# A change to a kernel

A Trainium2 kernel in Tile for eight cores. Each change is traced through the code before it is run; then its result is given, and at the end why.

## The inputs

From the reference program:

~~~python
kernel_name = 'mk_prb_d1_jaxref_r8_3ff0d7'
~~~

The reference program's inputs, by name, type and shape, before any split over the cores:

~~~text
L0_attn_x: bfloat16 [2, 1024, 128]
L0_attn_Wq: bfloat16 [128, 128]
L0_attn_bq: bfloat16 [128]
L0_attn_Wk: bfloat16 [128, 32]
L0_attn_bk: bfloat16 [32]
L0_attn_Wv: bfloat16 [128, 32]
L0_attn_bv: bfloat16 [32]
L0_attn_Wo: bfloat16 [128, 128]
L0_attn_bo: bfloat16 [128]
L0_ffn_Wg: bfloat16 [8, 128]
L0_ffn_W1: bfloat16 [8, 256, 128]
L0_ffn_b1: bfloat16 [8, 256]
L0_ffn_W2: bfloat16 [8, 256, 128]
L0_ffn_b2: bfloat16 [8, 256]
L0_ffn_W3: bfloat16 [8, 128, 256]
L0_ffn_b3: bfloat16 [8, 128]
~~~

## The kernel

This version passes the check below.

~~~python
import math
import numpy as np
import concourse.bass as bass
import concourse.tile as tile
from concourse import mybir
from concourse.libnrt import (
    PhysicalAddress,
    get_dma_mask_from_physical,
    logical_to_physical_core_id,
)
BF = mybir.dt.bfloat16
F32 = mybir.dt.float32
F16 = mybir.dt.float16
U32 = mybir.dt.uint32
AF = mybir.ActivationFunctionType
OP = mybir.AluOpType
EPS = 1e-5
BIG = -30000.0
def input_shard_spec():
    return {"L0_attn_x": ("core_a", None, None)}
def _bf(a):
    import ml_dtypes
    return np.ascontiguousarray(a).astype(ml_dtypes.bfloat16)
def _constants():
    ident = np.eye(128, dtype=np.float32)
    permq = np.zeros((128, 4, 4, 32), np.float32)
    permk = np.zeros((128, 4, 32), np.float32)
    for g in range(4):
        for d in range(8):
            for j in range(4):
                col = (4 * g + j) * 8
                for s, src in enumerate((d, d ^ 1, d, d ^ 1)):
                    permq[col + src, j, g, s * 8 + d] = 1.0
            for s, src in enumerate((d, d, d ^ 1, d ^ 1)):
                permk[g * 8 + src, g, s * 8 + d] = 1.0
    imask = np.zeros((4, 32, 4, 32), np.float32)
    for n in range(32):
        imask[:, n, :, n] = 1.0
    blob = np.concatenate(
        [
            ident,
            permq.reshape(128, 512),
            permk.reshape(128, 128),
            imask.reshape(128, 128),
            np.tile(np.arange(8, dtype=np.float32)[None], (128, 1)),
        ],
        axis=1,
    )
    maskt = np.zeros((4, 4, 32, 128), np.float32)
    for c in range(4):
        for n in range(32):
            for p in range(128):
                if p > 4 * n + c:
                    maskt[c, :, n, p] = BIG
    maskt = maskt.reshape(4, 128, 128)
    freq = np.exp(-(np.arange(0, 8, 2, dtype=np.float32) / 8) * np.log(np.float32(10000.0))).astype(np.float32)
    def tables(pos, kind):
        ang = pos[None, :].astype(np.float32) * freq[:, None]
        cos, sin = np.cos(ang), np.sin(ang)
        out = np.zeros((4, 4, 8, len(pos)), np.float32)
        for s in range(4):
            rot = (s % 2 == 1) if kind == "q" else (s >= 2)
            for d in range(8):
                if rot:
                    out[:, s, d] = (-sin if d % 2 == 0 else sin)[d // 2]
                else:
                    out[:, s, d] = cos[d // 2]
        return out.reshape(128, len(pos))
    csk = tables(np.arange(1024), "k").astype(np.float16)
    csq = np.stack([tables(np.arange(256) * 4 + c, "q") for c in range(4)]).astype(np.float16)
    return _bf(blob), _bf(maskt), csk, csq
def kernel(tc: tile.TileContext, ins: dict, outs: list) -> None:
    nc = tc.nc
    A = lambda k: ins["L0_attn_" + k]
    Fn = lambda k: ins["L0_ffn_" + k]
    out = outs[0]
    blob_d, maskt_d, csk_d, csq_d = [nc.inline_tensor(a, name=f"kc{i}") for i, a in enumerate(_constants())]
    SC = 1.0 / math.sqrt(8.0)
    ET = mybir.EngineType
    with (
        tc.sbuf_pool(name="c", bufs=1) as cp,
        tc.sbuf_pool(name="p", bufs=3) as pp,
        tc.psum_pool(name="sc", bufs=3) as scp,
        tc.psum_pool(name="o", bufs=1) as op_,
        tc.psum_pool(name="y", bufs=1) as yp,
        tc.tile_pool(name="d", bufs=1, space=bass.MemoryType.DRAM) as dp,
    ):
        def T(shape, dt, name):
            return cp.tile(shape, dt, name=name)
        def S2(name, shape=(128, 2, 512), dt=F32):
            return scp.tile(list(shape), dt, name=name, tag="sc")
        def mm(o, lhsT, rhs, start, stop):
            nc.tensor.matmul(o, lhsT, rhs, start=start, stop=stop, skip_group_check=True)
        xq = T([128, 2, 128], BF, "xq")
        xk = T([128, 2, 4, 128], BF, "xk")
        blob = T([128, 904], BF, "blob")
        maskt = T([128, 128], BF, "maskt")
        csk = T([128, 1024], F16, "csk")
        csq = T([128, 256], F16, "csq")
        vec1 = T([128, 128], BF, "vec1")
        wq = T([128, 128], BF, "wq")
        wk = T([128, 32], BF, "wk")
        wv = T([128, 32], BF, "wv")
        wo = T([128, 128], BF, "wo")
        bcol = T([128, 2], BF, "bcol")
        rows = T([1, 160], BF, "rows")
        b3 = T([8, 128], BF, "b3")
        w1t = T([128, 1, 2048], BF, "w1t")
        w2t = T([128, 1, 2048], BF, "w2t")
        w3t = T([128, 2, 1024], BF, "w3t")
        wz = T([128, 512], BF, "wz")
        mhalf = T([128, 4], F32, "mhalf")
        ones = T([1, 128], BF, "ones")
        vaug = T([128, 8, 4, 9], BF, "vaug")
        gath = T([128, 2, 2, 512], BF, "gath")
        PD = {(i, gp): T([128, 8, 128], BF, f"PD{i}{gp}") for i in (1, 2, 3) for gp in range(2)}
        ident = blob[:, 0:128]
        permq = blob[:, 128:640]
        permk = blob[0:32, 640:768]
        imask = blob[:, 768:896]
        iota8 = blob[:, 896:904]
        with tc.manual_schedule(engines={ET.PE, ET.Activation, ET.DVE, ET.Pool, ET.SP}):
            nc.vector.memset(wz[:], 0.0)
            nc.vector.memset(vec1[:], 0.0)
            nc.vector.memset(ones[:], 1.0)
            nc.vector.memset(mhalf[:], -0.5)
            scr = T([1, 2], F32, "scr")
            nc.vector.memset(scr[:], 0.0)
            x4 = A("x")[0].rearrange("(t p r) d -> p t (r d)", t=2, p=128, r=4)
            nc.sync.dma_start(out=blob[:], in_=blob_d[:, :])
            c_ac = nc.scalar.partition_id() % 4
            nc.scalar.dma_start(out=xq[:], in_=x4[:, :, bass.ds(c_ac * 128, 128)])
            nc.sync.dma_start(out=xk[:, 0].rearrange("p r d -> p (r d)"), in_=x4[:, 0, :])
            nc.gpsimd.dma_start(out=wk[:], in_=A("Wk")[:, :])
            nc.sync.dma_start(out=wq[:], in_=A("Wq")[:, :])
            nc.sync.dma_start_transpose(out=w1t[:], in_=Fn("W1")[:, :, :].rearrange("e f h -> (e f) h"))
            nc.scalar.activation(scr[:, 0:1], scr[:, 1:2], AF.Silu)
            nc.gpsimd.dma_start(out=vec1[0:16, :], in_=Fn("b1")[:, :].rearrange("e (f p) -> (e f) p", p=128))
            nc.gpsimd.dma_start(out=vec1[16:32, :], in_=Fn("b2")[:, :].rearrange("e (f p) -> (e f) p", p=128))
            nc.gpsimd.dma_start(out=vec1[32:40, :], in_=Fn("Wg")[:, :])
            nc.scalar.dma_start(out=csq[:], in_=csq_d[bass.ds(c_ac, 1), :, :].rearrange("o p n -> p (o n)"))
            nc.scalar.dma_start(out=xk[:, 1].rearrange("p r d -> p (r d)"), in_=x4[:, 1, :])
            nc.gpsimd.dma_start(out=bcol[:, 0:1], in_=A("bq")[:].rearrange("(d o) -> d o", o=1))
            nc.gpsimd.dma_start(out=bcol[0:32, 1:2], in_=A("bk")[:].rearrange("(d o) -> d o", o=1))
            nc.scalar.dma_start(out=csk[:], in_=csk_d[:, :])
            nc.scalar.dma_start(out=maskt[:], in_=maskt_d[bass.ds(c_ac, 1), :, :].rearrange("o p n -> p (o n)"))
            nc.gpsimd.dma_start(out=wv[:], in_=A("Wv")[:, :])
            nc.sync.dma_start_transpose(out=w2t[:], in_=Fn("W2")[:, :, :].rearrange("e f h -> (e f) h"))
            nc.sync.dma_start_transpose(out=w3t[:], in_=Fn("W3")[:, :, :].rearrange("e h f -> (e h) f"))
            nc.sync.dma_start(out=rows[:, 32:160], in_=A("bo")[:].rearrange("(o d) -> o d", o=1))
            nc.sync.dma_start(out=wo[:], in_=A("Wo")[:, :])
            nc.sync.dma_start(out=b3[:], in_=Fn("b3")[:, :])
            OB = op_.tile([128, 512], F32, name="OB")
            Y = yp.tile([128, 512], F32, name="Y")
            y = Y[:, 0:256].rearrange("p (t n) -> p t n", t=2)
            def warm(n):
                for _ in range(n):
                    mm(OB[:], wz[:, 0:128], wz[:], True, True)
            def fill(n):
                for _ in range(n):
                    mm(OB[:, 288:512], wz[:, 0:128], wz[:, 0:224], False, False)
            warm(9)
            def ln_stats(x, n, name):
                st = T([128, n, 6], F32, name + "st")
                mv = T([128, n, 2], F32, name + "mv")
                rs = T([128, n], F32, name + "rs")
                for i in range(n):
                    nc.vector.bn_stats(st[:, i, :], x[:, i, :])
                for i in range(n):
                    nc.vector.bn_aggr(mv[:, i, :], st[:, i, :])
                ve = T([128, n], F32, name + "ve")
                nc.vector.tensor_scalar(ve[:], mv[:, :, 1], EPS, None, OP.add)
                nc.gpsimd.tensor_tensor(rs[:], ve[:], mhalf[:, 0:n], OP.pow)
                return mv, rs
            def ln_apply(dst, x, mv, rs, i):
                nc.vector.tensor_scalar(dst, x[:, i, :], mv[:, i, 0:1], rs[:, i : i + 1], OP.subtract, OP.mult)
            xqn = T([128, 2, 128], BF, "xqn")
            xqf = T([128, 2, 128], F32, "xqf")
            xql = T([128, 2, 128], BF, "xql")
            xkn = T([128, 2, 4, 128], BF, "xkn")
            qmv, qrs = ln_stats(xq, 2, "q")
            nc.gpsimd.dma_start(out=rows[:, 0:32], in_=A("bv")[:].rearrange("(o d) -> o d", o=1))
            kmv0, krs0 = ln_stats(xk[:, 0], 4, "k0")
            pw = S2("pw", (128, 2048), BF)
            nc.tensor.transpose(pw[:, 0:128], wq[:], ident)
            nc.tensor.transpose(pw[0:32, 128:256], wk[:], ident)
            warm(2)
            wT = T([128, 128], BF, "wT")
            wkT = T([32, 128], BF, "wkT")
            nc.scalar.copy(wT[:], pw[:, 0:128])
            nc.scalar.copy(wkT[:], pw[0:32, 128:256])
            pw2 = S2("pw2")
            mm(pw2[:, 0, :], wT[:], permq, True, True)
            mm(pw2[:, 1, 0:128], wkT[:], permk, True, True)
            warm(4)
            wqA = T([128, 512], BF, "wqA")
            wkA = T([128, 128], BF, "wkA")
            nc.scalar.copy(wqA[:], pw2[:, 0, :])
            nc.scalar.copy(wkA[:], pw2[:, 1, 0:128])
            for t in range(2):
                ln_apply(xqn[:, t, :], xq, qmv, qrs, t)
            pt = S2("pt", (128, 2048), BF)
            for t in range(2):
                nc.tensor.transpose(pt[:, t * 128 : t * 128 + 128], xqn[:, t, :], ident)
            warm(2)
            xqT = T([128, 256], BF, "xqT")
            nc.scalar.copy(xqT[:], pt[:, 0:256])
            sT = T([128, 8, 512], BF, "sT")
            hT = T([128, 8, 512], BF, "hT")
            h2 = T([128, 8, 512], BF, "h2")
            def expert_mm(o, e, w, first):
                for f in range(2):
                    mm(o[:, f * 256 : f * 256 + 256], w[:, 0, (2 * e + f) * 128 : (2 * e + f + 1) * 128], xqT[:], first and f == 0, f == 1)
            def gate(i):
                g = S2("g")
                for k in range(2):
                    e = 2 * i + k
                    mm(g[:, k, :], vec1[:], ident[:, 2 * e : 2 * e + 2].unsqueeze(2).broadcast_to([128, 2, 256]), True, False)
                    expert_mm(g[:, k, :], e, w1t, False)
                nc.scalar.activation(sT[:, 2 * i : 2 * i + 2, :], g[:], AF.Silu)
            qA = T([128, 4, 256], BF, "qA")
            kA = T([128, 1024], BF, "kA")
            xkT = T([128, 1024], BF, "xkT")
            def q_proj(t, pq):
                pq = pq.rearrange("p (j n) -> p j n", j=4)
                for j in range(4):
                    mm(pq[:, j, :], wqA[:, j * 128 : j * 128 + 128], xqT[:, t * 128 : t * 128 + 128], j == 0, False)
                for j in range(4):
                    mm(pq[:, j, :], permq[:, j * 128 : j * 128 + 128], bcol[:, 0:1].broadcast_to([128, 128]), False, j == 3)
                nc.vector.tensor_tensor(
                    qA[:, :, t * 128 : t * 128 + 128], pq,
                    csq[:, t * 128 : t * 128 + 128].unsqueeze(1).broadcast_to([128, 4, 128]), OP.mult,
                )
            def k_trans(t, pk):
                pk = pk.bitcast(BF).rearrange("p (r n) -> p r n", r=4)
                for r in range(4):
                    nc.tensor.transpose(pk[:, r, 0:128], xkn[:, t, r, :], ident)
                nc.vector.tensor_copy(
                    xkT[:, t * 512 : t * 512 + 512].rearrange("p (n r) -> p r n", r=4), pk[:, :, 0:128]
                )
            def k_proj(t, pk):
                sl = slice(t * 512, t * 512 + 512)
                mm(pk, permk, bcol[0:32, 1:2].broadcast_to([32, 512]), True, False)
                mm(pk, wkA[:], xkT[:, sl], False, True)
                nc.vector.tensor_tensor(kA[:, sl], pk, csk[:, sl], OP.mult)
            def v_proj(t, pv, start):
                pv = pv.rearrange("p (i g d) -> p i g d", i=4, g=4)
                mm(pv, ones[:], rows[:, 0:32].unsqueeze(1).broadcast_to([1, 4, 32]), start, False)
                for i in range(4):
                    mm(pv[:, i, :, :], xkT[:, (4 * t + i) * 128 : (4 * t + i + 1) * 128], wv[:], False, i == 3)
                nc.vector.tensor_copy(vaug[:, 4 * t : 4 * t + 4, :, 0:8], pv)
            for i in range(4):
                ln_apply(xkn[:, 0, i, :], xk[:, 0], kmv0, krs0, i)
            for t in range(2):
                ln_apply(xqf[:, t, :], xq, qmv, qrs, t)
            nc.gpsimd.tensor_tensor(xql[:], xqf[:], xqn[:], OP.subtract)
            gate(0)
            gate(1)
            kq = S2("kq")
            k_trans(0, kq[:, 0, :])
            q_proj(0, kq[:, 1, :])
            gate(2)
            kv = S2("kv")
            k_proj(0, kv[:, 0, :])
            v_proj(0, kv[:, 1, 0:128], True)
            gate(3)
            nc.vector.memset(vaug[:, :, :, 8:9], 1.0)
            for (i, gp), tl in PD.items():
                nc.gpsimd.memset(tl[:, :, 0 : 32 * i], 0.0)
            gout = T([128, 16], F32, "gout")
            top = T([128, 2, 8], F32, "top")
            tix = T([128, 2, 8], U32, "tix")
            tif = T([128, 2, 2], F32, "tif")
            ex = T([128, 2], F32, "ex")
            df = T([128, 2], F32, "df")
            wts = T([128, 2, 2], F32, "wts")
            comb = T([128, 2, 8], F32, "comb")
            cmb2 = T([128, 2, 8], F32, "cmb2")
            combb = T([128, 16], BF, "combb")
            xqTl = T([128, 256], BF, "xqTl")
            wgT = T([128, 8], BF, "wgT")
            b2T = T([128, 16], F32, "b2T")
            combT = T([8, 2, 128], BF, "combT")
            comb_d = dp.tile([8, 256], BF, name="comb_d")
            combB = T([128, 8, 256], BF, "combB")
            def route1(pl):
                pl = pl.bitcast(BF)
                for t in range(2):
                    nc.tensor.transpose(pl[:, t * 128 : t * 128 + 128], xql[:, t, :], ident)
                nc.tensor.transpose(pl[:, 256:384], vec1[:], ident)
                nc.vector.tensor_copy(xqTl[:], pl[:, 0:256])
                nc.vector.tensor_copy(wgT[:], pl[:, 288:296])
                nc.vector.tensor_copy(b2T[:], pl[:, 272:288])
            def route2():
                pg = OB[:, 288:304]
                for t in range(2):
                    for k, xx in enumerate((xqT, xqTl)):
                        mm(pg[:, 8 * t : 8 * t + 8], xx[:, t * 128 : t * 128 + 128], wgT[:], t == 0 and k == 0, t == 1 and k == 1)
                nc.vector.tensor_copy(gout[:], pg)
                for t in range(2):
                    nc.vector.max(top[:, t, :], gout[:, 8 * t : 8 * t + 8])
                    nc.vector.max_index(tix[:, t, :], top[:, t, :], gout[:, 8 * t : 8 * t + 8])
                nc.vector.tensor_copy(tif[:], tix[:, :, 0:2])
                nc.vector.tensor_tensor(df[:], top[:, :, 1], top[:, :, 0], OP.subtract)
                nc.scalar.activation(ex[:], df[:], AF.Exp)
            def route3():
                nc.vector.tensor_scalar(df[:], ex[:], 1.0, None, OP.add)
                nc.vector.reciprocal(wts[:, :, 0], df[:])
                nc.vector.tensor_tensor(wts[:, :, 1], wts[:, :, 0], ex[:], OP.mult)
                for t in range(2):
                    nc.vector.tensor_scalar(comb[:, t, :], iota8, tif[:, t, 0:1], wts[:, t, 0:1], OP.is_equal, OP.mult)
                    nc.vector.tensor_scalar(cmb2[:, t, :], iota8, tif[:, t, 1:2], wts[:, t, 1:2], OP.is_equal, OP.mult)
                nc.vector.tensor_tensor(combb[:].rearrange("p (t e) -> p t e", t=2), comb[:], cmb2[:], OP.add)
                for t in range(2):
                    mm(y[:, t, :], ones[:], rows[:, 32:160], t == 0, False)
                pc = Y[0:8, 256:512].rearrange("e (t n) -> e t n", t=2)
                for t in range(2):
                    mm(pc[:, t, :], combb[:, 8 * t : 8 * t + 8], ident, False, True)
                nc.vector.tensor_copy(combT[:], pc)
                nc.sync.dma_start(out=comb_d[:], in_=combT[:].rearrange("e t n -> e (t n)"))
                nc.sync.dma_start(out=combB[:].rearrange("p e n -> p (e n)"), in_=comb_d[:].rearrange("a b -> (a b)").partition_broadcast(128))
            def k_ln1():
                mv, rs = ln_stats(xk[:, 1], 4, "k1")
                for i in range(4):
                    ln_apply(xkn[:, 1, i, :], xk[:, 1], mv, rs, i)
            def value(i):
                v = S2("vv")
                for k in range(2):
                    expert_mm(v[:, k, :], 2 * i + k, w2t, True)
                for k in range(2):
                    e = 2 * i + k
                    for f in range(2):
                        fs = slice(f * 256, f * 256 + 256)
                        nc.vector.scalar_tensor_tensor(hT[:, e, fs], v[:, k, fs], b2T[:, 2 * e + f : 2 * e + f + 1], sT[:, e, fs], OP.add, OP.mult)
                    nc.gpsimd.tensor_tensor(
                        h2[:, e, :].rearrange("p (f n) -> p f n", f=2),
                        hT[:, e, :].rearrange("p (f n) -> p f n", f=2),
                        combB[:, e, :].unsqueeze(1).broadcast_to([128, 2, 256]),
                        OP.mult,
                    )
            def y_bias():
                for t in range(2):
                    mm(y[:, t, :], combT[:, t, :], b3[:], False, False)
            def down(e):
                for f in range(2):
                    for t in range(2):
                        mm(y[:, t, :], h2[:, e, f * 256 + t * 128 : f * 256 + t * 128 + 128], w3t[:, f, e * 128 : e * 128 + 128], False, False)
            O = OB[:, 0:288].rearrange("p (t h d) -> p t h d", t=2, h=16)
            at = T([128, 2, 16, 8], BF, "at")
            rc = T([128, 2, 16], F32, "rc")
            atT = T([128, 2, 128], BF, "atT")
            fin = T([128, 2, 128], BF, "fin")
            blocks = [(0, 0), (0, 1), (1, 0), (0, 2), (1, 1), (0, 3), (1, 2), (1, 5), (1, 3), (1, 6), (1, 4), (1, 7)]
            nb = len(blocks)
            def qk(i, gps):
                if i >= nb:
                    return
                t, kb = blocks[i]
                d = kb - 4 * t
                q0 = max(0, 32 * d)
                for gp in gps:
                    s = scores[(i, gp)] = S2("s", (128, 2, 4, 128))
                    for gl in range(2):
                        r = 32 * (2 * gp + gl)
                        mm(s[:, gl, :, q0:], kA[r : r + 32, kb * 128 : kb * 128 + 128], qA[r : r + 32, :, t * 128 + q0 : t * 128 + 128], True, d < 0)
                if d >= 0:
                    for gp in gps:
                        for gl in range(2):
                            r = 32 * (2 * gp + gl)
                            mm(scores[(i, gp)][:, gl, :, q0 : q0 + 32], maskt[r : r + 32, :], imask[r : r + 32, :].rearrange("p (j n) -> p j n", j=4), False, True)
            scores = {}
            def exp_(i, gp):
                t, kb = blocks[i]
                d = kb - 4 * t
                q0 = max(0, 32 * d)
                P = PD[(d, gp)] if d >= 1 else pp.tile([128, 8, 128], BF, name="P", tag="P")
                nc.scalar.activation(P[:, :, q0:], scores.pop((i, gp))[:].rearrange("p a b c -> p (a b) c")[:, :, q0:], AF.Exp, scale=SC)
                return P
            def pvm(i, gp, P):
                t, kb = blocks[i]
                for hl in range(8):
                    g = 2 * gp + hl // 4
                    mm(O[:, t, 8 * gp + hl, :], P[:, hl, :], vaug[:, kb, g, :], i == 0 and gp == 0 and hl == 0, kb == 7)
            def norm(t):
                nc.vector.reciprocal(rc[:, t, :], O[:, t, :, 8])
                nc.vector.tensor_tensor(at[:, t], O[:, t, :, 0:8], rc[:, t, :].unsqueeze(2).broadcast_to([128, 16, 8]), OP.mult)
            def proj_a(t):
                pa = S2("pa", (128, 2048), BF)
                nc.tensor.transpose(pa[:, 0:128], at[:, t].rearrange("p h d -> p (h d)"), ident)
                nc.vector.tensor_copy(atT[:, t, :], pa[:, 0:128])
            def proj_b(t):
                mm(y[:, t, :], atT[:, t, :], wo[:], False, True)
                nc.vector.tensor_tensor(fin[:, t, :], y[:, t, :], xq[:, t, :], OP.add)
            V = lambda i: (lambda: value(i))
            D = lambda e: (lambda: down(e))
            def k1_part():
                k1 = S2("k1")
                k_trans(1, k1[:, 0, :])
                k_proj(1, k1[:, 1, :])
                v_proj(1, OB[:, 304:432], False)
            q1 = S2("q1")
            q_proj(1, q1[:, 0, :])
            route1(q1[:, 1, :])
            qk(0, (0, 1))
            route2()
            extra = {
                0: (False, [route3, k_ln1], []),
                1: (True, [V(0)], []),
                2: (True, [k1_part], [y_bias]),
                3: (False, [], []),
                4: (True, [V(1)], [D(0), D(1)]),
                5: (False, [], []),
                6: (True, [V(2)], [lambda: norm(0), D(2), D(3)]),
                7: (False, [], []),
                8: (True, [V(3)], [D(4), D(5)]),
                9: (True, [lambda: proj_a(0)], []),
                10: (False, [D(6)], [D(7)]),
                11: (False, [], []),
            }
            for i in range(nb):
                P0 = exp_(i, 0)
                P1 = exp_(i, 1)
                split, xa, xb = extra[i]
                qk(i + 1, (0,) if split else (0, 1))
                pvm(i, 0, P0)
                for fn in xa:
                    fn()
                if split:
                    qk(i + 1, (1,))
                pvm(i, 1, P1)
                for fn in xb:
                    fn()
            norm(1)
            proj_a(1)
            for t in range(2):
                proj_b(t)
            nc.gpsimd.memset(gath[:], 0.0)
        with tc.collective(replica_groups=[list(range(8))], shared_outs=[gath[:]], sems=1) as cc:
            (recv,) = cc.sems
            for arm in tc.SwitchCoreId([mybir.EngineType.Pool], n=256):
                lg = arm.logical
                r0 = lg - lg % 8
                r = lg % 8
                node = arm.node_id_4
                phys = lambda k: logical_to_physical_core_id(k, node, trn_type="TRN2")
                p0 = PhysicalAddress.from_phys(phys(r0), node_id=node)
                for t in range(2):
                    cc.remote_dma(
                        gath[:, t, r // 4, (r % 4) * 128 : (r % 4) * 128 + 128], fin[:, t, :],
                        remote_sem=recv, pid=p0.pnc, routing_id=p0.rid,
                        dma_engine_mask=get_dma_mask_from_physical(arm.pa.phys, p0.phys),
                    )
                if r == 0:
                    n = sum(bin(get_dma_mask_from_physical(phys(r0 + k), p0.phys)).count("1") for k in range(8))
                    cc.wait_inc(recv, 2 * n, acquire=[gath[:]])
        for t in range(2):
            nc.sync.dma_start(
                out=out[:, 512 * t : 512 * t + 512, :].rearrange("b (p c) d -> p b (c d)", c=4),
                in_=gath[:, t, :, :],
            )
~~~

## The check

Each version is built for the chip and then run in the instruction-level simulator with its race detector on. The run must end, and the outputs must be finite and agree with the reference within bounds. A version can fail by a data race, a semaphore race, a deadlock, NaN or inf, wrong values, a read of memory that it has not written, or a refusal by the build. The simulator fills memory that was never written with NaN and refuses most reads of bytes that still belong to an earlier tile. Tile gives a tile its slot at its first write; tiles of one tag take their slots in the order in which the code first writes them, while other ready work may be reordered; a deadlock over slots is found when the kernel is built.

## Change 1, to the kernel above

~~~diff
--- before.py
+++ after.py
@@ -150,37 +150,38 @@
             nc.sync.dma_start(out=rows[:, 32:160], in_=A("bo")[:].rearrange("(o d) -> o d", o=1))
             nc.sync.dma_start(out=wo[:], in_=A("Wo")[:, :])
             nc.sync.dma_start(out=b3[:], in_=Fn("b3")[:, :])
-            OB = op_.tile([128, 512], F32, name="OB")
-            Y = yp.tile([128, 512], F32, name="Y")
-            y = Y[:, 0:256].rearrange("p (t n) -> p t n", t=2)
+            W = op_.tile([128, 512], F32, name="W", tag="o")
+            def TO(name):
+                return op_.tile([128, 512], F32, name=name, tag="o")
+            def TY(name):
+                return yp.tile([128, 512], F32, name=name, tag="y")
             def warm(n):
                 for _ in range(n):
-                    mm(OB[:], wz[:, 0:128], wz[:], True, True)
-            def fill(n):
-                for _ in range(n):
-                    mm(OB[:, 288:512], wz[:, 0:128], wz[:, 0:224], False, False)
+                    mm(W[:], wz[:, 0:128], wz[:], True, True)
             warm(9)
-            def ln_stats(x, n, name):
-                st = T([128, n, 6], F32, name + "st")
-                mv = T([128, n, 2], F32, name + "mv")
-                rs = T([128, n], F32, name + "rs")
-                for i in range(n):
-                    nc.vector.bn_stats(st[:, i, :], x[:, i, :])
+            def ln_tiles(n, name):
+                return [T([128, n] + sh, F32, name + nm) for nm, sh in (("st", [6]), ("mv", [2]), ("ve", []), ("rs", []))]
+            def ln_bn(x, tl, r):
+                for i in r:
+                    nc.vector.bn_stats(tl[0][:, i, :], x[:, i, :])
+            def ln_rs(tl, n):
+                st, mv, ve, rs = tl
                 for i in range(n):
                     nc.vector.bn_aggr(mv[:, i, :], st[:, i, :])
-                ve = T([128, n], F32, name + "ve")
                 nc.vector.tensor_scalar(ve[:], mv[:, :, 1], EPS, None, OP.add)
                 nc.gpsimd.tensor_tensor(rs[:], ve[:], mhalf[:, 0:n], OP.pow)
-                return mv, rs
-            def ln_apply(dst, x, mv, rs, i):
+            def ln_apply(dst, x, tl, i):
+                mv, rs = tl[1], tl[3]
                 nc.vector.tensor_scalar(dst, x[:, i, :], mv[:, i, 0:1], rs[:, i : i + 1], OP.subtract, OP.mult)
             xqn = T([128, 2, 128], BF, "xqn")
             xqf = T([128, 2, 128], F32, "xqf")
             xql = T([128, 2, 128], BF, "xql")
             xkn = T([128, 2, 4, 128], BF, "xkn")
-            qmv, qrs = ln_stats(xq, 2, "q")
+            lq, lk0, lk1 = ln_tiles(2, "q"), ln_tiles(4, "k0"), ln_tiles(4, "k1")
+            ln_bn(xq, lq, range(2))
+            ln_rs(lq, 2)
+            ln_bn(xk[:, 0], lk0, range(4))
             nc.gpsimd.dma_start(out=rows[:, 0:32], in_=A("bv")[:].rearrange("(o d) -> o d", o=1))
-            kmv0, krs0 = ln_stats(xk[:, 0], 4, "k0")
             pw = S2("pw", (128, 2048), BF)
             nc.tensor.transpose(pw[:, 0:128], wq[:], ident)
             nc.tensor.transpose(pw[0:32, 128:256], wk[:], ident)
@@ -198,7 +199,8 @@
             nc.scalar.copy(wqA[:], pw2[:, 0, :])
             nc.scalar.copy(wkA[:], pw2[:, 1, 0:128])
             for t in range(2):
-                ln_apply(xqn[:, t, :], xq, qmv, qrs, t)
+                ln_apply(xqn[:, t, :], xq, lq, t)
+            ln_rs(lk0, 4)
             pt = S2("pt", (128, 2048), BF)
             for t in range(2):
                 nc.tensor.transpose(pt[:, t * 128 : t * 128 + 128], xqn[:, t, :], ident)
@@ -249,21 +251,24 @@
                 for i in range(4):
                     mm(pv[:, i, :, :], xkT[:, (4 * t + i) * 128 : (4 * t + i + 1) * 128], wv[:], False, i == 3)
                 nc.vector.tensor_copy(vaug[:, 4 * t : 4 * t + 4, :, 0:8], pv)
+            for t in range(2):
+                ln_apply(xqf[:, t, :], xq, lq, t)
+            nc.gpsimd.tensor_tensor(xql[:], xqf[:], xqn[:], OP.subtract)
+            ln_bn(xk[:, 1], lk1, range(3))
             for i in range(4):
-                ln_apply(xkn[:, 0, i, :], xk[:, 0], kmv0, krs0, i)
-            for t in range(2):
-                ln_apply(xqf[:, t, :], xq, qmv, qrs, t)
-            nc.gpsimd.tensor_tensor(xql[:], xqf[:], xqn[:], OP.subtract)
+                ln_apply(xkn[:, 0, i, :], xk[:, 0], lk0, i)
+            ln_bn(xk[:, 1], lk1, range(3, 4))
+            ln_rs(lk1, 4)
             gate(0)
             gate(1)
-            kq = S2("kq")
-            k_trans(0, kq[:, 0, :])
-            q_proj(0, kq[:, 1, :])
             gate(2)
-            kv = S2("kv")
-            k_proj(0, kv[:, 0, :])
-            v_proj(0, kv[:, 1, 0:128], True)
+            k_trans(0, TY("pkt0")[:])
             gate(3)
+            k_proj(0, TO("pk0")[:])
+            q_proj(0, TY("pq0")[:])
+            v_proj(0, TO("pv0")[:, 0:128], True)
+            for i in range(4):
+                ln_apply(xkn[:, 1, i, :], xk[:, 1], lk1, i)
             nc.vector.memset(vaug[:, :, :, 8:9], 1.0)
             for (i, gp), tl in PD.items():
                 nc.gpsimd.memset(tl[:, :, 0 : 32 * i], 0.0)
@@ -292,7 +297,7 @@
                 nc.vector.tensor_copy(wgT[:], pl[:, 288:296])
                 nc.vector.tensor_copy(b2T[:], pl[:, 272:288])
             def route2():
-                pg = OB[:, 288:304]
+                pg = TY("pg")[:, 0:16]
                 for t in range(2):
                     for k, xx in enumerate((xqT, xqTl)):
                         mm(pg[:, 8 * t : 8 * t + 8], xx[:, t * 128 : t * 128 + 128], wgT[:], t == 0 and k == 0, t == 1 and k == 1)
@@ -311,18 +316,12 @@
                     nc.vector.tensor_scalar(comb[:, t, :], iota8, tif[:, t, 0:1], wts[:, t, 0:1], OP.is_equal, OP.mult)
                     nc.vector.tensor_scalar(cmb2[:, t, :], iota8, tif[:, t, 1:2], wts[:, t, 1:2], OP.is_equal, OP.mult)
                 nc.vector.tensor_tensor(combb[:].rearrange("p (t e) -> p t e", t=2), comb[:], cmb2[:], OP.add)
-                for t in range(2):
-                    mm(y[:, t, :], ones[:], rows[:, 32:160], t == 0, False)
-                pc = Y[0:8, 256:512].rearrange("e (t n) -> e t n", t=2)
-                for t in range(2):
-                    mm(pc[:, t, :], combb[:, 8 * t : 8 * t + 8], ident, False, True)
+                pc = TY("pc")[0:8, 0:256].rearrange("e (t n) -> e t n", t=2)
+                for t in range(2):
+                    mm(pc[:, t, :], combb[:, 8 * t : 8 * t + 8], ident, True, True)
                 nc.vector.tensor_copy(combT[:], pc)
                 nc.sync.dma_start(out=comb_d[:], in_=combT[:].rearrange("e t n -> e (t n)"))
                 nc.sync.dma_start(out=combB[:].rearrange("p e n -> p (e n)"), in_=comb_d[:].rearrange("a b -> (a b)").partition_broadcast(128))
-            def k_ln1():
-                mv, rs = ln_stats(xk[:, 1], 4, "k1")
-                for i in range(4):
-                    ln_apply(xkn[:, 1, i, :], xk[:, 1], mv, rs, i)
             def value(i):
                 v = S2("vv")
                 for k in range(2):
@@ -332,19 +331,31 @@
                     for f in range(2):
                         fs = slice(f * 256, f * 256 + 256)
                         nc.vector.scalar_tensor_tensor(hT[:, e, fs], v[:, k, fs], b2T[:, 2 * e + f : 2 * e + f + 1], sT[:, e, fs], OP.add, OP.mult)
+            def weigh(i):
+                for e in (2 * i, 2 * i + 1):
                     nc.gpsimd.tensor_tensor(
                         h2[:, e, :].rearrange("p (f n) -> p f n", f=2),
                         hT[:, e, :].rearrange("p (f n) -> p f n", f=2),
                         combB[:, e, :].unsqueeze(1).broadcast_to([128, 2, 256]),
                         OP.mult,
                     )
+            hold = {}
             def y_bias():
+                yb = hold["Y"] = TY("Y")
+                y = hold["y"] = yb[:, 0:256].rearrange("p (t n) -> p t n", t=2)
+                for t in range(2):
+                    mm(y[:, t, :], ones[:], rows[:, 32:160], t == 0, False)
                 for t in range(2):
                     mm(y[:, t, :], combT[:, t, :], b3[:], False, False)
+            def fill(n):
+                for _ in range(n):
+                    mm(hold["Y"][:, 256:512], wz[:, 0:128], wz[:, 0:256], False, False)
             def down(e):
+                y = hold["y"]
                 for f in range(2):
                     for t in range(2):
                         mm(y[:, t, :], h2[:, e, f * 256 + t * 128 : f * 256 + t * 128 + 128], w3t[:, f, e * 128 : e * 128 + 128], False, False)
+            OB = TO("OB")
             O = OB[:, 0:288].rearrange("p (t h d) -> p t h d", t=2, h=16)
             at = T([128, 2, 16, 8], BF, "at")
             rc = T([128, 2, 16], F32, "rc")
@@ -389,31 +400,29 @@
                 nc.tensor.transpose(pa[:, 0:128], at[:, t].rearrange("p h d -> p (h d)"), ident)
                 nc.vector.tensor_copy(atT[:, t, :], pa[:, 0:128])
             def proj_b(t):
+                y = hold["y"]
                 mm(y[:, t, :], atT[:, t, :], wo[:], False, True)
                 nc.vector.tensor_tensor(fin[:, t, :], y[:, t, :], xq[:, t, :], OP.add)
             V = lambda i: (lambda: value(i))
+            H = lambda i: (lambda: weigh(i))
             D = lambda e: (lambda: down(e))
-            def k1_part():
-                k1 = S2("k1")
-                k_trans(1, k1[:, 0, :])
-                k_proj(1, k1[:, 1, :])
-                v_proj(1, OB[:, 304:432], False)
+            F = lambda n: (lambda: fill(n))
             q1 = S2("q1")
             q_proj(1, q1[:, 0, :])
-            route1(q1[:, 1, :])
+            route1(TY("pl")[:])
             qk(0, (0, 1))
             route2()
             extra = {
-                0: (False, [route3, k_ln1], []),
-                1: (True, [V(0)], []),
-                2: (True, [k1_part], [y_bias]),
-                3: (False, [], []),
-                4: (True, [V(1)], [D(0), D(1)]),
-                5: (False, [], []),
-                6: (True, [V(2)], [lambda: norm(0), D(2), D(3)]),
-                7: (False, [], []),
-                8: (True, [V(3)], [D(4), D(5)]),
-                9: (True, [lambda: proj_a(0)], []),
+                0: (True, [V(0)], [route3, H(0)]),
+                1: (False, [lambda: k_trans(1, TY("pkt1")[:])], [lambda: k_proj(1, TY("pk1")[:])]),
+                2: (True, [V(1), H(1)], [lambda: v_proj(1, OB[:, 304:432], False)]),
+                3: (False, [y_bias], [F(1)]),
+                4: (True, [V(2), H(2)], [F(1)]),
+                5: (False, [F(1)], []),
+                6: (True, [V(3), H(3)], [D(0), D(1), lambda: norm(0)]),
+                7: (False, [D(2)], []),
+                8: (True, [lambda: proj_a(0)], [D(3), D(4)]),
+                9: (False, [D(5)], []),
                 10: (False, [D(6)], [D(7)]),
                 11: (False, [], []),
             }
~~~

### Trace

1. Hunks in the diff's order.
   - `OB`/`Y` become rotating tiles: tag "o" (pool `op_`, bufs=1) and tag "y" (pool `yp`, bufs=1). `warm` writes `W`.
   - `ln_stats` splits into `ln_tiles`, `ln_bn`, `ln_rs`; `ln_apply` takes the tile list.
   - The k0 statistics finish after the `xqn` applies.
   - `xqf`/`xql` and the xk[:,1] statistics move ahead of the gates. `k_trans(0)`, `k_proj(0)`, `q_proj(0)`, `v_proj(0)` move to tags "y"/"o".
   - `pg` and `pc` become "y" tiles; `pc` uses start=True. The bo row matmul moves into `y_bias`.
   - `value` loses its Pool half to `weigh`. `hold` carries `Y`; `fill` targets Y[:,256:512]. `OB` is taken late.
   - `k1_part` is broken up, `route1` uses a "y" tile, and the `extra` table changes.

2. PSUM space. Tag "sc" holds three [128,2,512] F32 tiles, 4 KiB each, so 6 banks. Tags "o" and "y" hold one 2 KiB tile each. The total is 8 banks, which the PSUM page of the Trainium skill gives as the whole. `pw`/`pt` as (128,2048) BF are also 4 KiB. It fits exactly.

3. Tag "o" order: `W` (9+2+4+2 warm matmuls, all before the gates), `pk0`, `pv0`, `OB`. Is `W` written after `pk0`? The last `warm(2)` follows the xqn transposes, ahead of `gate(0)`, and no entry of `extra` calls `warm`. `pk0` is read by the kA multiply, `pv0` by the vaug copy, and `OB` is first written by pvm(0). One slot suffices, each predecessor's last reader being earlier in code.

4. Tag "y" order: `pkt0`, `pq0`, `pl`, `pg`, `pc` (i=0, xb), `pkt1` (i=1, xa), `pk1` (i=1, xb), `Y` (i=3, xa). Could a later user touch an earlier tile? `pkt0` ends with the xkT copy, `pq0` with the qA multiply, `pl` with three copies, `pg` with gout, `pc` with combT, `pkt1` with xkT, `pk1` with kA. After `Y` no further "y" tile appears. Every release is a DVE read coded before the next first write, so no cycle arises here.

5. Slots of "sc" against in-order PE. Before the loop the live three are q1, s(0,0), s(0,1). At i=0 (split) s(1,0) takes q1's slot after the qA multiply, `vv` takes s(0,0)'s after exp, s(1,1) takes s(0,1)'s after exp. Do those exps need later PE work? No: ACT first runs `ex`, which needs `pg`, already coded. At i=1 the pair s(2,0), s(2,1) needs s(1,0) and vv0 or s(1,1), freed by exp and by the stt lines. Those stt lines need b2T from `route1` and sT from the gates, all earlier. At i=6 V(3) has the same pattern, and at i=8 `pa` fills the middle slot, freed by the atT copy. At i=10 and 11 only unsplit pairs or nothing remain, then `pa` for t=1. No wait points forward.

6. DVE order around i=0: V(0)'s stt, then route3. V(0)'s matmuls sit before `pvm(0,1)`; route3's `pc` matmul comes after it and needs combb from DVE and ex from ACT. Its combT copy follows. H(0) comes after the combB DMA in code, so Pool waits on a writer already traced. H(1), H(2), H(3) at i=2, 4, 6 follow their own V in the same list.

7. `pc` uses `True, True` twice in one bank. The second start clears bits over the bank, but the first 128 columns are finished and nothing accumulates on them. The skill's PSUM page says only bits are cleared, not data. The copy reads both halves intact.

8. `Y` bits. `y[:,0]` starts with True, clearing the bank's bits; `y[:,1]` with False overwrites. The combT/b3 matmuls add. `fill` writes columns 256–511 with start False where bits are clear: zeros overwrite, and later fills add zero. Those columns are never read and the y columns lie outside. wz[:,0:256] is 256 wide, matching. `hold["Y"]` is set at i=3 xa, before F(1) in i=3 xb; `hold["y"]` precedes D(0) at i=6 and both `proj_b`.

9. `OB` bits. Only pvm(0) with gp=0, hl=0 uses start. v_proj(1) at i=2 xb starts False at 304:432: its bits are clear from pvm(0), no earlier write in this tile set them, so the bias overwrites and the four products add. Does the missing route2 start in OB matter? pvm(0) supplies its own clear; old bits from `W` or `pv0` vanish with it. Columns 0:288 keep their sums, since v_proj issues no start.

10. Who produces keys and values in time? Block index 7, (1,5), is the first with kb≥4. Its qk is issued at i=6; kA[512:] is written at i=1, and vaug[4:8] at i=2. Both precede. `k_trans(1)` reads xkn[:,1], written by the four applies after `v_proj(0)`. Those need lk1: ln_bn over 0,1,2, then 3, then ln_rs over four, so all four rows exist. lk0's rs is made before the xkn[:,0] applies. xql reads xqf and xqn, both already written.

11. Coverage in `extra`: V 0–3, H 0–3, D 0–7 once each. D(0) and D(1) at i=6 need H(0); D(6) at i=10 needs H(3) at i=6. norm(0) at i=6 follows the last t=0 block, index 5. proj_a(0) at i=8 reads `at` from norm(0).

12. Names and shapes. `ln_tiles` returns st, mv, ve, rs in that order; `ln_apply` takes indices 1 and 3, right. `[128, n] + []` is a 2-D shape. Removed names (`Y`, `kmv0`, `k_ln1`, `k1_part`) have no surviving use. `pl`'s bitcast gives 1024 BF columns, with 384 used. The Pool ops in `weigh`, the pow and the subtract have SBUF operands only.

13. Concurrent PE and DVE in one bank: DVE reads O columns (norm(0)) or 304:432 while later pvm writes OB. These share one tile, so bank-level dependencies order them.

14. Weighing: no step left a failure open. The riskiest access is v_proj(1) accumulating without start inside `OB`. It is closed by `i == 0 and gp == 0 and hl == 0`, which clears the bank first. A pass is forecast, with residual doubt over build details of the rotating tags.

Verdict before the run: it passes the check (chance of passing: 88 in 100).

### Result

The version passed the check.

## Why change 1 passed

A near version read memory that it had not written, or went out of bounds:

~~~text
concourse.bass_interp.WorkerFailure: Worker process crashed during simulation: 1 (exit code 1), 2 (exit code 1), 3 (exit code 1), 4 (exit code 1), 5 (exit code 1), 6 (exit code 1), 7 (exit code 1), 8 (exit code 1)
Worker 1 raised RuntimeError: Attempt to read data for sbuf tensor combB_351 (id: 76) accessed memory that's uninitialized
(The other workers' errors are in this exception's `raised`, and on stderr.)
~~~

From that version to this one:

~~~diff
--- before.py
+++ after.py
@@ -332,4 +332,6 @@
                         fs = slice(f * 256, f * 256 + 256)
                         nc.vector.scalar_tensor_tensor(hT[:, e, fs], v[:, k, fs], b2T[:, 2 * e + f : 2 * e + f + 1], sT[:, e, fs], OP.add, OP.mult)
+            def weigh(i):
+                for e in (2 * i, 2 * i + 1):
                     nc.gpsimd.tensor_tensor(
                         h2[:, e, :].rearrange("p (f n) -> p f n", f=2),
@@ -403,4 +405,5 @@
                 nc.vector.tensor_tensor(fin[:, t, :], y[:, t, :], xq[:, t, :], OP.add)
             V = lambda i: (lambda: value(i))
+            H = lambda i: (lambda: weigh(i))
             D = lambda e: (lambda: down(e))
             F = lambda n: (lambda: fill(n))
@@ -411,11 +414,11 @@
             route2()
             extra = {
-                0: (True, [V(0)], [route3]),
+                0: (True, [V(0)], [route3, H(0)]),
                 1: (False, [lambda: k_trans(1, TY("pkt1")[:])], [lambda: k_proj(1, TY("pk1")[:])]),
-                2: (True, [V(1)], [lambda: v_proj(1, OB[:, 304:432], False)]),
+                2: (True, [V(1), H(1)], [lambda: v_proj(1, OB[:, 304:432], False)]),
                 3: (False, [y_bias], [F(1)]),
-                4: (True, [V(2)], [F(1)]),
+                4: (True, [V(2), H(2)], [F(1)]),
                 5: (False, [F(1)], []),
-                6: (True, [V(3)], [D(0), D(1), lambda: norm(0)]),
+                6: (True, [V(3), H(3)], [D(0), D(1), lambda: norm(0)]),
                 7: (False, [D(2)], []),
                 8: (True, [lambda: proj_a(0)], [D(3), D(4)]),
~~~

The change moves `route3` into the second list of `i = 0`, behind `V(0)` in the first. `route3` alone fills `combB`, through `combT`, `comb_d` and two `nc.sync.dma_start` calls.

In the near version the Pool multiply with `combB[:, e, :]` as operand stands inside `value`. `V(0)` runs in `xa`, `route3` later in `xb`. Tile derives dependencies from the order in which the code traces accesses, so that multiply had no earlier writer to wait for. The message says it: `sbuf tensor combB_351` "accessed memory that's uninitialized". It names no instruction; the multiply is the only reader of `combB` in the code, so it is the one that failed.

The passing version moves the multiply to `weigh` and lists `[route3, H(0)]`, so the read of experts 0 and 1 is traced after the broadcast DMA and waits for it. `H(1)`, `H(2)` and `H(3)` come at `i` = 2, 4 and 6. `hT` is safe as well: `V(0)` precedes `H(0)`.

In the starting kernel the multiply stood in `value` too, but `route3` was at `i = 0` and `V(0)` at `i = 1`, so the writer came first.

The rule rests on the code's order and Tile's dependency tracking; the message shows its breach.

The trace in hindsight. Step 6 decided it: "Pool waits on a writer already traced" is what the near version lacked. Step 14 names another access, `v_proj(1)` inside `OB`, as the riskiest, while the near run failed at `combB`. The recounts hold: 6 + 2 = 8 banks, 9 + 2 + 4 + 2 warm matmuls, eight "y" tiles, block index 7 as `(1, 5)`, and `D(0)` to `D(7)` once each. One remark in step 1 is false: `xqf` and `xql` did not move ahead of the gates, since the starting kernel already wrote them before `gate(0)`; they moved ahead of the `xkn[:, 0]` applies. Only the `xk[:, 1]` statistics moved ahead of the gates. The verdict did not rest on it. The pass settles, for the simulator, the doubt about the rotating "o" and "y" tags; the chip was not run. No step rested on left-out lines.

To carry over. When a change moves the producer of a buffer later in a Tile kernel's schedule table, check that every reader hidden inside another scheduled helper is still traced after it. Here that meant splitting the reader out of `value` and listing it behind `route3`.
